# A change to a kernel

A Trainium2 kernel in Tile for eight cores. Each change is traced through the code before it is run; then its result is given, and at the end why.

## The inputs

From the reference program:

~~~python
kernel_name = 'mk_cond_seq_d2_seqx_r4_d7d582'
~~~

The reference program's inputs, by name, type and shape, before any split over the cores:

~~~text
x: bfloat16 [2, 1024, 256]
cond_1024: bfloat16 [2, 256]
L0_cond_W_mod: bfloat16 [256, 1536]
L0_cond_b_mod: bfloat16 [1536]
L0_cond_W_qkv: bfloat16 [256, 3072]
L0_cond_W_out: bfloat16 [1024, 256]
L0_cond_b_out: bfloat16 [256]
L0_cond_W1: bfloat16 [256, 1024]
L0_cond_b1: bfloat16 [1024]
L0_cond_W2: bfloat16 [1024, 256]
L0_cond_b2: bfloat16 [256]
L1_cond_norm_g: bfloat16 [256]
L1_cond_norm_b: bfloat16 [256]
L1_cond_Wq: bfloat16 [256, 256]
L1_cond_bq: bfloat16 [256]
L1_cond_Wk: bfloat16 [256, 256]
L1_cond_bk: bfloat16 [256]
L1_cond_Wv: bfloat16 [256, 256]
L1_cond_bv: bfloat16 [256]
L1_cond_emb_W: bfloat16 [256, 512]
L1_cond_emb_b: bfloat16 [512]
L1_cond_sn_g: bfloat16 [256]
L1_cond_sn_b: bfloat16 [256]
L1_cond_out_W: bfloat16 [256, 256]
L1_cond_out_b: bfloat16 [256]
~~~

## The kernel

This version passes the check below.

~~~python
from contextlib import ExitStack
from concourse import bass, mybir
from concourse.libnrt import get_dma_mask_from_physical, logical_to_physical_core_id
from concourse.masks import make_identity
BF = mybir.dt.bfloat16
F32 = mybir.dt.float32
ALU = mybir.AluOpType
ACTF = mybir.ActivationFunctionType
AX = mybir.AxisListType
ET = mybir.EngineType
GROUP = [list(range(8))]
EPS = 1e-5
SET_LN_EXP, SET_GELU, SET_SILU = 6, 10, 18
THR = 64.0
def input_shard_spec():
    return {"x": ("core_a", None, None), "cond_1024": ("core_a", None)}
def kernel(tc, ins, outs):
    nc = tc.nc
    with ExitStack() as ctx:
        const = ctx.enter_context(tc.sbuf_pool(name="const", bufs=1))
        wk = ctx.enter_context(tc.sbuf_pool(name="wk", bufs=2))
        ctx.enter_context(tc.manual_schedule())
        P = lambda shape, dt, name: const.tile(shape, dt, name=name)
        dma = nc.sync.dma_start
        def load_table(i):
            nc.scalar.add_instruction(mybir.InstLoadActFuncSet(
                name=nc.get_next_instruction_name(), engine=ET.Activation, act_func_set_id=i))
        RB = P([128, 3072], BF, "RB")
        cown = P([128, 256], BF, "cown")
        nc.gpsimd.memset(cown[:], 0.0)
        nc.gpsimd.dma_start(out=cown[0:1, :], in_=ins["cond_1024"][:, :])
        ident = P([128, 128], BF, "ident")
        make_identity(nc, ident[:])
        bm = P([128, 8], F32, "bm")
        nc.gpsimd.memset(bm[:], 1.0)
        nc.gpsimd.affine_select(out=bm[:], in_=bm[:], compare_op=ALU.is_ge, fill=0.0, base=0,
                                pattern=[[-16, 8]], channel_multiplier=1)
        nc.gpsimd.affine_select(out=bm[:], in_=bm[:], compare_op=ALU.is_ge, fill=0.0, base=15,
                                pattern=[[16, 8]], channel_multiplier=-1)
        nc.gpsimd.memset(RB[:], 0.0)
        xt = P([128, 2, 4, 256], BF, "xt")
        xv = ins["x"][0, :, :].rearrange("(g h p) f -> p h g f", p=128, h=2)
        zero = P([128, 512], BF, "zero")
        nc.vector.memset(zero[:], 0.0)
        bmod = P([128, 1536], BF, "bmod")
        nc.vector.memset(bmod[:], 0.0)
        wmod1 = P([128, 2, 512], BF, "wmod1")
        wmod_v = ins["L0_cond_W_mod"][:, :].rearrange("(c p) n -> p c n", p=128)
        wqkv_v = ins["L0_cond_W_qkv"][:, :].rearrange("(c p) n -> p c n", p=128)
        row = lambda name: ins[name][:].rearrange("(a n) -> a n", a=1)
        nc.scalar.dma_start(out=xt[:, 0, 0:2, :], in_=xv[:, 0, 0:2, :])
        dma(out=xt[:, 0, 2:4, :], in_=xv[:, 0, 2:4, :])
        dma(out=wmod1[:], in_=wmod_v[:, :, 0:512])
        nc.scalar.dma_start(out=bmod[0:1, :], in_=row("L0_cond_b_mod"))
        load_table(SET_LN_EXP)
        dma(out=xt[:, 1, :, :], in_=xv[:, 1, :, :])
        pid = nc.sync.partition_id()
        gidx = pid % 4
        wqkv = P([128, 3, 2, 256], BF, "wqkv")
        for s in (1, 0, 2):
            dma(out=wqkv[:, s, :, :], in_=wqkv_v[:, :, bass.ds(gidx * 256 + s * 1024, 256)])
        wmod2 = P([128, 2, 1024], BF, "wmod2")
        dma(out=wmod2[:], in_=wmod_v[:, :, 512:1536])
        bcr = {}
        def load_bc(key, src):
            bcr[key] = P([128, 256], BF, "bc_" + key)
            dma(out=bcr[key][:], in_=src.to_broadcast([128, 256]))
        load_bc("b_gmsa", row("L0_cond_b_mod")[:, 512:768])
        load_bc("b_gmlp", row("L0_cond_b_mod")[:, 1280:1536])
        wout = P([128, 8, 256], BF, "wout")
        dma(out=wout[:], in_=ins["L0_cond_W_out"][:, :].rearrange("(k p) n -> p k n", p=128))
        load_bc("b_out", row("L0_cond_b_out"))
        xown = P([128, 2, 256], BF, "xown")
        dma(out=xown[:], in_=ins["x"][0, bass.ds(gidx * 256, 256), :].rearrange("(h p) f -> p h f", p=128))
        embw = P([128, 2, 512], BF, "embw")
        dma(out=embw[:], in_=ins["L1_cond_emb_W"][:, :].rearrange("(c p) n -> p c n", p=128))
        rows = {}
        off = 0
        for nm, n in (("L1_cond_emb_b", 512), ("L1_cond_norm_g", 256), ("L1_cond_norm_b", 256),
                      ("L1_cond_sn_g", 256), ("L1_cond_sn_b", 256), ("L0_cond_b1", 1024), ("L1_cond_bq", 256),
                      ("L1_cond_bv", 256)):
            rows[nm] = RB[:, off:off + n]
            dma(out=RB[0:1, off:off + n], in_=row(nm))
            off += n
        w1 = P([128, 2, 1024], BF, "w1")
        dma(out=w1[:], in_=ins["L0_cond_W1"][:, :].rearrange("(c p) n -> p c n", p=128))
        load_bc("b2", row("L0_cond_b2"))
        load_bc("gate", ins["cond_1024"][:, :])
        load_bc("out_b", row("L1_cond_out_b"))
        w2 = P([128, 8, 256], BF, "w2")
        dma(out=w2[:], in_=ins["L0_cond_W2"][:, :].rearrange("(k p) n -> p k n", p=128))
        lw = {}
        for nm in ("Wk", "Wv", "Wq", "out_W"):
            lw[nm] = P([128, 2, 256], BF, "l_" + nm)
            dma(out=lw[nm][:], in_=ins["L1_cond_" + nm][:, :].rearrange("(c p) n -> p c n", p=128))
        wall = P([128, 2, 3072], BF, "wall")
        dma(out=wall[:], in_=wqkv_v)
        ones128 = P([128, 128], BF, "ones128")
        nc.vector.memset(ones128[:], 1.0)
        epsc = P([128, 1], F32, "epsc")
        nc.vector.memset(epsc[:], EPS)
        mhalf = P([128, 2], F32, "mhalf")
        nc.vector.memset(mhalf[:], -0.5)
        par = P([128, 2], F32, "par")
        def f_par():
            nc.vector.tensor_reduce(out=par[:], in_=bm[:].rearrange("p (a i) -> p i a", i=2), axis=AX.X, op=ALU.add)
        vv = P([128, 2, 8, 33], BF, "vv")
        nc.gpsimd.memset(vv[:, :, :, 32:33], 1.0)
        ots = [P([128, 8, 128], BF, f"ot{i}") for i in range(4)]
        for t in ots:
            nc.gpsimd.memset(t[:], 0.0)
        ga = [P([128, 8, 256], BF, f"ga{h}") for h in range(2)]
        b4_dve = (nc.vector.partition_id() // 4) * 4
        attn = ExitStack()
        ps = attn.enter_context(tc.psum_pool(name="ps", bufs=2))
        S_ = lambda shape=[128, 1024], dt=F32: ps.tile(shape, dt, name="s", tag="s", bufs=2)
        O_ = lambda: ps.tile([128, 2, 512], F32, name="o", tag="o", bufs=1)
        M_ = lambda shape=[128, 512], dt=F32: ps.tile(shape, dt, name="m", tag="m", bufs=2)
        mm = nc.tensor.matmul
        wu = S_()[:, 0:512]
        def warm(n):
            for _ in range(n):
                mm(wu, lhsT=zero[:, 0:128], rhs=zero[:], start=True, stop=True)
        warm(6)
        pid_pe = nc.tensor.partition_id()
        b4_pe = (pid_pe // 4) * 4
        gidx_pe = pid_pe % 4
        def colmm(out, r, off, first):
            mm(out, lhsT=r[:, off:off + 128], rhs=ones128[:, 0:1], start=first, stop=True, skip_group_check=True)
        xn = P([128, 2, 4, 256], BF, "xn")
        xnT = P([128, 2, 1024], BF, "xnT")
        mv = P([128, 2, 4, 2], F32, "mv")
        rs = P([128, 2, 4], F32, "rs")
        nmr = P([128, 2, 4], F32, "nmr")
        def stats(h, gs):
            st = wk.tile([128, 4, 6], F32, name="st")
            for g in gs:
                nc.vector.bn_stats(out=st[:, g, :], in_=xt[:, h, g, :])
            for g in gs:
                nc.vector.bn_aggr(out=mv[:, h, g, :], in_=st[:, g, :])
        def rstd(h):
            nc.scalar.activation(out=rs[:, h, :], in_=mv[:, h, :, 1], func=ACTF.Ln, bias=epsc[:])
            nc.scalar.activation(out=rs[:, h, :], in_=rs[:, h, :], func=ACTF.Exp, scale=-0.5)
        stats(0, [2, 3])
        stats(0, [0, 1])
        pct = O_()
        pc = pct[:, 0, 0:2]
        for c in range(2):
            colmm(pc[:, c:c + 1], cown, c * 128, c == 0)
        se = wk.tile([128, 2], F32, name="se")
        sc_own = P([128, 2], BF, "sc_own")
        rstd(0)
        stats(1, [0])
        nc.vector.tensor_scalar(out=se[:], in0=pc, scalar1=-1.0, scalar2=80.0, op0=ALU.mult, op1=ALU.min)
        nc.scalar.activation(out=se[:], in_=se[:], func=ACTF.Exp)
        warm(4)
        def neg_mr(h):
            nc.vector.scalar_tensor_tensor(out=nmr[:, h, :], in0=mv[:, h, :, 0], scalar=-1.0, in1=rs[:, h, :],
                                           op0=ALU.mult, op1=ALU.mult)
        def norm_dve(h, g):
            nc.vector.tensor_scalar(out=xn[:, h, g, :], in0=xt[:, h, g, :], scalar1=mv[:, h, g, 0:1],
                                    scalar2=rs[:, h, g:g + 1], op0=ALU.subtract, op1=ALU.mult)
        def norm_act(h, g):
            nc.scalar.activation(out=xn[:, h, g, :], in_=xt[:, h, g, :], func=ACTF.Identity,
                                 scale=rs[:, h, g:g + 1], bias=nmr[:, h, g:g + 1])
        scB = P([128, 2, 128], BF, "scB")
        neg_mr(0)
        norm_act(0, 3)
        norm_dve(0, 0)
        nc.vector.tensor_scalar(out=se[:], in0=se[:], scalar1=1.0, scalar2=None, op0=ALU.add)
        norm_dve(0, 1)
        nc.vector.reciprocal(out=se[:], in_=se[:])
        norm_dve(0, 2)
        nc.vector.tensor_tensor(out=sc_own[:], in0=pc, in1=se[:], op=ALU.mult)
        stats(1, [1])
        pm = pct[:, 1, 0:4]
        for j in range(4):
            colmm(pm[:, j:j + 1], bmod, j * 128, j == 0)
        for j in range(4):
            for c in range(2):
                mm(pm[:, j:j + 1], lhsT=wmod1[:, c, j * 128:(j + 1) * 128], rhs=sc_own[:, c:c + 1],
                   start=False, stop=True, skip_group_check=True)
        modc = P([128, 4], F32, "modc")
        nc.vector.tensor_copy(out=modc[:, 0:2], in_=pm[:, 0:2])
        nc.vector.tensor_scalar(out=modc[:, 2:4], in0=pm[:, 2:4], scalar1=1.0, scalar2=None, op0=ALU.add)
        def transp(h, c, t):
            for g in range(4):
                nc.tensor.transpose(t[:, g * 128:(g + 1) * 128], xn[:, h, g, c * 128:(c + 1) * 128], ident[:])
        def modulate(h, c, t, eng):
            o = xnT[:, c, h * 512:(h + 1) * 512]
            if eng == "d":
                nc.vector.tensor_scalar(out=o, in0=t[:, 0:512], scalar1=modc[:, 2 + c:3 + c], scalar2=modc[:, c:c + 1],
                                        op0=ALU.mult, op1=ALU.add)
            else:
                nc.scalar.activation(out=o, in_=t[:, 0:512], func=ACTF.Identity, scale=modc[:, 2 + c:3 + c],
                                     bias=modc[:, c:c + 1])
        tE = [M_([128, 512], BF), M_([128, 512], BF)]
        for c in range(2):
            transp(0, c, tE[c])
        stats(1, [2])
        def modpart(c, lo, hi, eng):
            o = xnT[:, c, lo:hi]
            if eng == "d":
                nc.vector.tensor_scalar(out=o, in0=tE[c][:, lo:hi], scalar1=modc[:, 2 + c:3 + c],
                                        scalar2=modc[:, c:c + 1], op0=ALU.mult, op1=ALU.add)
            else:
                nc.scalar.activation(out=o, in_=tE[c][:, lo:hi], func=ACTF.Identity, scale=modc[:, 2 + c:3 + c],
                                     bias=modc[:, c:c + 1])
        modpart(0, 0, 512, "d")
        modpart(1, 0, 512, "a")
        stats(1, [3])
        ve = wk.tile([128, 4], F32, name="ve4")
        nc.vector.tensor_scalar(out=ve[:], in0=mv[:, 1, :, 1], scalar1=EPS, scalar2=None, op0=ALU.add)
        nc.gpsimd.tensor_tensor(out=rs[:, 1, :], in0=ve[:], in1=mhalf[:, 0:1].to_broadcast([128, 4]), op=ALU.pow)
        QT = [P([128, 1024], BF, f"QT{p}") for p in range(2)]
        KT = [P([128, 1024], BF, f"KT{p}") for p in range(2)]
        V = P([128, 8, 4, 65], BF, "V")
        nc.gpsimd.memset(V[:, :, :, 64:65], 1.0)
        steps = {}
        def qk(p, s, h, eng="d", part=None):
            key = ("qk", p, s, h)
            if part != 1:
                steps[key] = M_()
            t = steps[key]
            for c in range(2) if part is None else (part,):
                mm(t[:], lhsT=wqkv[:, s, c, p * 128:(p + 1) * 128], rhs=xnT[:, c, h * 512:(h + 1) * 512],
                   start=(c == 0), stop=(c == 1))
            if part == 0:
                return
            dst = (QT if s == 0 else KT)[p][:, h * 512:(h + 1) * 512]
            if eng == "a":
                nc.scalar.copy(out=dst, in_=t[:])
            else:
                nc.vector.tensor_copy(out=dst, in_=t[:])
        def vtile(t2, part=None):
            if part != 1:
                steps[t2] = M_()
            t = steps[t2]
            for i in range(2) if part is None else (part,):
                for c in range(2):
                    mm(t[:, i * 256:(i + 1) * 256], lhsT=xnT[:, c, (t2 * 2 + i) * 128:(t2 * 2 + i + 1) * 128],
                       rhs=wqkv[:, 2, c, :], start=(c == 0), stop=(c == 1))
            if part == 0:
                return
            nc.vector.tensor_copy(out=V[:, t2 * 2:t2 * 2 + 2, :, 0:64],
                                  in_=t[:].rearrange("p (a h d) -> p a h d", a=2, h=4))
        qk(0, 1, 0, "d")
        qk(0, 0, 0, "a")
        vtile(0)
        for g in range(4):
            norm_dve(1, g)
        units = [(h, p, kt) for p in range(2) for h in range(2) for kt in range(8)]
        NU = len(units)
        st_s, st_p = {}, {}
        acc = {}
        OTr = {}
        def emit_s(u):
            h, p, kt = units[u]
            s = S_()
            for e in range(2):
                r = slice(e * 64, (e + 1) * 64)
                mm(s[:, e * 512:(e + 1) * 512], lhsT=KT[p][r, kt * 128:(kt + 1) * 128],
                   rhs=QT[p][r, h * 512:(h + 1) * 512], start=True, stop=True)
            st_s[u] = s
        def emit_exp(u):
            pe = wk.tile([128, 1024], BF, name="pexp", bufs=5)
            nc.scalar.activation(out=pe[:], in_=st_s.pop(u)[:], func=ACTF.Exp, scale=0.125)
            st_p[u] = pe
        def emit_pv(u):
            h, p, kt = units[u]
            if kt == 0:
                acc[(h, p)] = O_()
            o = acc[(h, p)][:, :, 0:260].rearrange("q e (c d) -> q e c d", c=4)
            for e in range(2):
                for c in range(4):
                    mm(o[:, e, c, :], lhsT=st_p[u][:, e * 512 + c * 128:e * 512 + (c + 1) * 128],
                       rhs=V[:, kt, p * 2 + e, :], start=(kt == 0 and c == 0), stop=(kt == 7), skip_group_check=True)
        def emit_norm(hp):
            o = acc.pop(hp)[:, :, 0:260].rearrange("q e (c d) -> q e c d", c=4)
            r = wk.tile([128, 2, 4], F32, name="rsum")
            nc.vector.reciprocal(out=r[:], in_=o[:, :, :, 64])
            on = wk.tile([128, 4, 2, 64], BF, name="on")
            nc.vector.tensor_tensor(out=on[:].rearrange("q c e d -> q e c d"), in0=o[:, :, :, 0:64],
                                    in1=r[:].unsqueeze(3).to_broadcast([128, 2, 4, 64]), op=ALU.mult)
            return on
        def emit_send(hp, on, dve=()):
            t = M_([128, 4, 128], BF)
            for c in range(4):
                nc.tensor.transpose(t[:, c, :], on[:, c, :, :].rearrange("q e d -> q (e d)"), ident[:])
            for f in dve:
                f()
            ot = ots[hp[0] * 2 + hp[1]]
            nc.vector.tensor_copy(out=ot[:, bass.ds(b4_dve, 4), :], in_=t[:])
            d = P([128, 8, 128], BF, f"OTr{hp[0]}{hp[1]}")
            OTr[hp] = d
            with tc.collective(replica_groups=GROUP, shared_outs=[d[:]], sems=1) as cc:
                inc = cc.remote_dma_broadcast_einops(d[:], ot[:], remote_sem=cc.sems[0], rearrange="R p S f -> S p R f")
                cc.wait_inc(cc.sems[0], inc, acquire=[d[:]])
        def f_odd_tr():
            ts = [M_([128, 512], BF) for _ in range(2)]
            for c in range(2):
                transp(1, c, ts[c])
            for c in range(2):
                modulate(1, c, ts[c], "d")
        cols = P([128, 24], F32, "cols")
        colA = P([128, 2], F32, "colA")
        colB = P([128, 2], F32, "colB")
        scm = P([128, 2], F32, "scm")
        colt = {}
        def f_cols0():
            t = M_([128, 12])
            for j in range(4):
                colmm(t[:, j:j + 1], bmod, 768 + j * 128, j == 0)
                for c in range(2):
                    mm(t[:, j:j + 1], lhsT=wmod2[:, c, 256 + j * 128:384 + j * 128], rhs=sc_own[:, c:c + 1],
                       start=False, stop=True, skip_group_check=True)
            for j in range(8):
                colmm(t[:, 4 + j:5 + j], rows["L0_cond_b1"], j * 128, False)
            nc.vector.tensor_copy(out=cols[:, 8:10], in_=t[:, 0:2])
            nc.vector.tensor_scalar(out=scm[:], in0=t[:, 2:4], scalar1=1.0, scalar2=None, op0=ALU.add)
            nc.vector.tensor_copy(out=cols[:, 16:24], in_=t[:, 4:12])
        def f_cols1(t):
            first = True
            for i, nm in enumerate(("L1_cond_norm_g", "L1_cond_norm_b", "L1_cond_sn_g", "L1_cond_sn_b")):
                for c in range(2):
                    colmm(t[:, i * 2 + c:i * 2 + c + 1], rows[nm], c * 128, first)
                    first = False
            for j in range(4):
                colmm(t[:, 8 + j:9 + j], rows["L1_cond_emb_b"], j * 128, False)
                for c in range(2):
                    mm(t[:, 8 + j:9 + j], lhsT=embw[:, c, j * 128:j * 128 + 128], rhs=sc_own[:, c:c + 1],
                       start=False, stop=True, skip_group_check=True)
        def f_cols1_ev(t):
            nc.vector.tensor_copy(out=cols[:, 0:8], in_=t[:, 0:8])
            nc.vector.tensor_copy(out=cols[:, 12:16], in_=t[:, 8:12])
            s1p = wk.tile([128, 2], F32, name="s1p")
            nc.vector.tensor_scalar(out=s1p[:], in0=cols[:, 12:14], scalar1=1.0, scalar2=None, op0=ALU.add)
            nc.vector.tensor_tensor(out=colA[:], in0=s1p[:], in1=cols[:, 4:6], op=ALU.mult)
            nc.vector.tensor_tensor(out=colB[:], in0=s1p[:], in1=cols[:, 6:8], op=ALU.mult)
            nc.vector.tensor_tensor(out=colB[:], in0=colB[:], in1=cols[:, 14:16], op=ALU.add)
        brows = {k: v[:] for k, v in bcr.items()}
        gmr = P([128, 2, 256], BF, "gmrows")
        def f_scB():
            nc.vector.tensor_copy(out=scB[:], in_=sc_own[:].unsqueeze(2).to_broadcast([128, 2, 128]))
        def f_brow(i):
            off, k = ((0, "gmsa"), (768, "gmlp"))[i]
            t = M_([128, 256])
            for c in range(2):
                mm(t[:], lhsT=scB[:, c, :], rhs=wmod2[:, c, off:off + 256], start=(c == 0), stop=(c == 1))
            nc.vector.tensor_tensor(out=gmr[:, i, :], in0=t[:], in1=brows["b_" + k], op=ALU.add)
            brows[k] = gmr[:, i, :]
        def f_memga():
            for t in ga:
                nc.gpsimd.memset(t[:], 0.0)
        woutb = P([128, 8, 256], BF, "woutb")
        w2b = P([128, 8, 256], BF, "w2b")
        owb = P([128, 2, 256], BF, "owb")
        res0 = P([128, 2, 256], F32, "res0")
        gb2 = P([128, 256], F32, "gb2")
        gob = P([128, 256], F32, "gob")
        def f_fold_wout(q):
            sl = slice(q * 4, q * 4 + 4)
            nc.vector.tensor_tensor(out=woutb[:, sl, :], in0=wout[:, sl, :],
                                    in1=brows["gmsa"].unsqueeze(1).to_broadcast([128, 4, 256]), op=ALU.mult)
        def f_fold_w2(q):
            sl = slice(q * 4, q * 4 + 4)
            nc.vector.tensor_tensor(out=w2b[:, sl, :], in0=w2[:, sl, :],
                                    in1=brows["gmlp"].unsqueeze(1).to_broadcast([128, 4, 256]), op=ALU.mult)
        def f_res():
            tmp = wk.tile([128, 256], F32, name="gbo")
            nc.gpsimd.tensor_tensor(out=tmp[:], in0=brows["gmsa"], in1=brows["b_out"], op=ALU.mult)
            nc.gpsimd.tensor_tensor(out=res0[:], in0=xown[:], in1=tmp[:].unsqueeze(1).to_broadcast([128, 2, 256]),
                                    op=ALU.add)
            nc.gpsimd.tensor_tensor(out=gb2[:], in0=brows["gmlp"], in1=brows["b2"], op=ALU.mult)
        def f_fold_ow():
            nc.gpsimd.tensor_tensor(out=owb[:], in0=lw["out_W"][:],
                                    in1=brows["gate"].unsqueeze(1).to_broadcast([128, 2, 256]), op=ALU.mult)
            nc.gpsimd.tensor_tensor(out=gob[:], in0=brows["gate"], in1=brows["out_b"], op=ALU.mult)
        x1 = P([128, 2, 256], F32, "x1")
        x2 = P([128, 2, 256], F32, "x2")
        res1 = P([128, 2, 256], F32, "res1")
        res2 = P([128, 2, 256], F32, "res2")
        hT = P([128, 2, 2, 128], BF, "hT")
        gT = P([128, 2, 8, 128], BF, "gT")
        lnv = {}
        def outproj(h, t, ps_=(0, 1)):
            for p in ps_:
                for g in range(4):
                    mm(t[:, 0:256], lhsT=OTr[(h, p)][:, bass.ds(b4_pe + g, 1), :].rearrange("p a j -> p (a j)"),
                       rhs=woutb[:, g * 2 + p, :], start=(p == 0 and g == 0), stop=(p == 1 and g == 3))
        def ln_stats(key, srcs, eng="a"):
            n = len(srcs)
            st = wk.tile([128, n, 6], F32, name="lst", bufs=4)
            m = wk.tile([128, n, 2], F32, name="lmv", bufs=4)
            r = wk.tile([128, n], F32, name="lrs", bufs=4)
            for i, src in enumerate(srcs):
                nc.vector.bn_stats(out=st[:, i, :], in_=src)
            for i in range(n):
                nc.vector.bn_aggr(out=m[:, i, :], in_=st[:, i, :])
            lnv[key] = (m, r)
            if eng == "p":
                ve = wk.tile([128, n], F32, name="lve", bufs=4)
                nc.vector.tensor_scalar(out=ve[:], in0=m[:, :, 1], scalar1=EPS, scalar2=None, op0=ALU.add)
                nc.gpsimd.tensor_tensor(out=r[:], in0=ve[:], in1=mhalf[:, 0:n], op=ALU.pow)
        def ln_rstd(key):
            m, r = lnv[key]
            nc.scalar.activation(out=r[:], in_=m[:, :, 1], func=ACTF.Ln, bias=epsc[:])
            nc.scalar.activation(out=r[:], in_=r[:], func=ACTF.Exp, scale=-0.5)
        def ln_apply(key, src, i=0):
            m, r = lnv[key]
            o = wk.tile([128, 256], BF, name="lno", bufs=4)
            nc.vector.tensor_scalar(out=o[:], in0=src, scalar1=m[:, i, 0:1], scalar2=r[:, i:i + 1], op0=ALU.subtract,
                                    op1=ALU.mult)
            return o
        def transpose2(o, t):
            for c in range(2):
                nc.tensor.transpose(t[:, c, :], o[:, c * 128:(c + 1) * 128], ident[:])
        def evac2(dst, t, sc, sh):
            for c in range(2):
                nc.vector.tensor_scalar(out=dst[:, c, :], in0=t[:, c, :], scalar1=sc[:, c:c + 1],
                                        scalar2=sh[:, c:c + 1], op0=ALU.mult, op1=ALU.add)
        def ff1_bias(t, half):
            for i in range(4):
                k = half * 4 + i
                mm(t[:, i * 128:(i + 1) * 128], lhsT=rows["L0_cond_b1"][:, k * 128:(k + 1) * 128], rhs=ones128[:],
                   start=(i == 0), stop=False, skip_group_check=True)
        def ff1(t, half, h, fresh=False):
            for i in range(4):
                k = half * 4 + i
                for c in range(2):
                    mm(t[:, i * 128:(i + 1) * 128], lhsT=w1[:, c, k * 128:(k + 1) * 128], rhs=hT[:, h, c, :],
                       start=(fresh and c == 0), stop=(c == 1), skip_group_check=True)
        ind = P([128, 2], BF, "ind")
        nc.gpsimd.memset(ind[:], 0.0)
        for e in range(2):
            nc.gpsimd.memset(ind[e * 64:(e + 1) * 64, e:e + 1], 1.0)
        okc = P([128, 1], BF, "okc")
        nc.gpsimd.memset(okc[:], 0.0)
        sq = {}
        gt = {}
        def g_sq(s, p):
            sq[(s, p)] = P([128, 1024], BF, f"sq{s}{p}")
            src = (QT if s == 0 else KT)[p]
            nc.gpsimd.tensor_tensor(out=sq[(s, p)][:], in0=src[:], in1=src[:], op=ALU.mult)
        def g_mm(s, p):
            if "t" not in gt:
                gt["t"] = M_([128, 2, 2, 2, 8])
            for c in range(8):
                mm(gt["t"][:, s, p, :, c], lhsT=sq[(s, p)][:, c * 128:(c + 1) * 128], rhs=ind[:],
                   start=(s == 0 and p == 0 and c == 0), stop=True, skip_group_check=True)
        def g_red():
            gt["n"] = wk.tile([128, 2, 4], BF, name="gn")
            nc.vector.tensor_reduce(out=gt["n"][:].rearrange("q s a -> q (s a)"),
                                    in_=gt["t"][:].rearrange("q s p e c -> q (s p e) c"), axis=AX.X, op=ALU.max)
        def g_tr():
            t = M_([128, 2, 128], BF)
            for s in range(2):
                nc.tensor.transpose(t[0:4, s, :], gt["n"][:, s, :], ident[:])
            m = wk.tile([4, 2], F32, name="gmx")
            nc.vector.tensor_reduce(out=m[:], in_=t[0:4, :, :], axis=AX.X, op=ALU.max)
            nc.vector.tensor_tensor(out=m[:, 0:1], in0=m[:, 0:1], in1=m[:, 1:2], op=ALU.mult)
            nc.vector.tensor_scalar(out=okc[0:4, :], in0=m[:, 0:1], scalar1=(8 * THR) ** 2, scalar2=None, op0=ALU.is_le)
        fl = P([128, 1], F32, "fl")
        fg = P([128, 8, 1], F32, "fg")
        slowi = P([128, 1], mybir.dt.int32, "slowi")
        def g_send():
            t = M_([128, 1])
            mm(t[:], lhsT=ones128[:], rhs=okc[:], start=True, stop=True)
            nc.vector.tensor_copy(out=fl[:], in_=t[:])
            with tc.collective(replica_groups=GROUP, shared_outs=[fg[:]], sems=1) as cc:
                inc = cc.remote_dma_broadcast_einops(fg[:], fl[:], remote_sem=cc.sems[0], repeat="R p f -> S p R f")
                cc.wait_inc(cc.sems[0], inc, acquire=[fg[:]])
        def g_flag():
            c = wk.tile([128, 1], F32, name="gct")
            nc.vector.tensor_reduce(out=c[:], in_=fg[:, :, 0], axis=AX.X, op=ALU.add)
            nc.vector.tensor_scalar(out=slowi[:], in0=c[:], scalar1=31.5, scalar2=None, op0=ALU.is_lt)
        def g_load():
            gt["rv"] = nc.values_load(slowi[0:1, 0:1], engines=(ET.PE, ET.Activation, ET.DVE, ET.Pool, ET.SP), min_val=0,
                                      max_val=1, skip_runtime_bounds_check_because="written as 0 or 1 by a comparison")
        def safe_attention():
            load_table(SET_LN_EXP)
            res = P([128, 2, 8, 128], BF, "slow")
            with tc.For_i(0, 8, 1) as hp:
                tq = M_([128, 2, 128])
                for h in range(2):
                    for c in range(2):
                        mm(tq[:, h, :], lhsT=wall[:, c, bass.ds(hp * 128, 128)],
                           rhs=xnT[:, c, bass.ds(gidx_pe * 128 + h * 512, 128)], start=(c == 0), stop=(c == 1))
                q2 = wk.tile([128, 2, 128], BF, name="q2")
                nc.vector.tensor_copy(out=q2[:], in_=tq[:])
                tk = S_()
                for n in range(2):
                    for c in range(2):
                        mm(tk[:, n * 512:(n + 1) * 512], lhsT=wall[:, c, bass.ds(hp * 128 + 1024, 128)],
                           rhs=xnT[:, c, n * 512:(n + 1) * 512], start=(c == 0), stop=(c == 1))
                k2 = wk.tile([128, 1024], BF, name="k2", bufs=1)
                nc.vector.tensor_copy(out=k2[:], in_=tk[:])
                tv = S_()
                for n in range(8):
                    for c in range(2):
                        mm(tv[:, n * 128:(n + 1) * 128], lhsT=xnT[:, c, n * 128:(n + 1) * 128],
                           rhs=wall[:, c, bass.ds(hp * 128 + 2048, 128)], start=(c == 0), stop=(c == 1))
                v2 = wk.tile([128, 8, 128], BF, name="v2", bufs=1)
                nc.vector.tensor_copy(out=v2[:].rearrange("q a b -> q (a b)"), in_=tv[:])
                for h in range(2):
                    on2 = wk.tile([128, 128], BF, name="on2")
                    for e in range(2):
                        r = slice(e * 64, (e + 1) * 64)
                        s = S_()
                        for n in range(2):
                            mm(s[:, n * 512:(n + 1) * 512], lhsT=q2[r, h, :], rhs=k2[r, n * 512:(n + 1) * 512],
                               start=True, stop=True)
                        nm = wk.tile([128, 2], F32, name="snm")
                        nc.vector.tensor_reduce(out=nm[:, 0:1], in_=s[:], axis=AX.X, op=ALU.max)
                        nc.vector.tensor_scalar(out=nm[:, 0:1], in0=nm[:, 0:1], scalar1=-0.125, scalar2=None, op0=ALU.mult)
                        pr = wk.tile([128, 1024], BF, name="pexp", bufs=5)
                        nc.scalar.activation(out=pr[:], in_=s[:], func=ACTF.Exp, scale=0.125, bias=nm[:, 0:1],
                                             accum_out=nm[:, 1:2])
                        tt = S_([128, 8, 128], BF)
                        for n in range(8):
                            nc.tensor.transpose(tt[:, n, :], pr[:, n * 128:(n + 1) * 128], ident[:])
                        pT = wk.tile([128, 8, 128], BF, name="pT2", bufs=1)
                        nc.vector.tensor_copy(out=pT[:], in_=tt[:])
                        to = M_([128, 64])
                        for n in range(8):
                            mm(to[:], lhsT=pT[:, n, :], rhs=v2[:, n, r], start=(n == 0), stop=(n == 7))
                        nc.vector.reciprocal(out=nm[:, 1:2], in_=nm[:, 1:2])
                        nc.vector.tensor_scalar(out=on2[:, r], in0=to[:], scalar1=nm[:, 1:2], scalar2=None, op0=ALU.mult)
                    to = M_([128, 128], BF)
                    nc.tensor.transpose(to[:], on2[:], ident[:])
                    nc.vector.tensor_copy(out=res[:, h, bass.ds(hp, 1), :].rearrange("q a b -> q (a b)"), in_=to[:])
            rv = res[:].rearrange("q h (g p) t -> q h p g t", p=2)
            for h in range(2):
                for p in range(2):
                    nc.vector.tensor_copy(out=OTr[(h, p)][:, bass.ds(b4_dve, 4), :], in_=rv[:, h, p, :, :])
            po = M_([128, 256])
            outproj(0, po)
            nc.vector.tensor_tensor(out=x1[:, 0, :], in0=po[:], in1=res0[:, 0, :], op=ALU.add)
            ln_stats("l2_0s", [x1[:, 0, :]])
            ln_rstd("l2_0s")
            o = ln_apply("l2_0s", x1[:, 0, :])
            t = M_([128, 2, 128], BF)
            transpose2(o, t)
            evac2(hT[:, 0, :, :], t, scm, cols[:, 8:10])
            load_table(SET_GELU)
        t0 = {}
        def f_t0_op(p):
            if p == 0:
                t0["po"] = M_([128, 256])
            outproj(0, t0["po"], (p,))
            if p == 1:
                nc.vector.tensor_tensor(out=x1[:, 0, :], in0=t0["po"][:], in1=res0[:, 0, :], op=ALU.add)
                ln_stats("l2_0", [x1[:, 0, :]], "p")
        def f_t0_apply():
            t0["o"] = ln_apply("l2_0", x1[:, 0, :])
        fill = {u: [] for u in range(NU + 1)}
        post = {u: [] for u in range(NU + 1)}
        fill[0] = [f_odd_tr]
        fill[1] = [lambda: qk(0, 1, 1), lambda: vtile(1)]
        fill[3] = [lambda: vtile(2, 0)]
        fill[4] = [lambda: vtile(2, 1), lambda: qk(0, 0, 1, "d", 0)]
        fill[5] = [lambda: qk(0, 0, 1, "d", 1), lambda: vtile(3, 0)]
        fill[6] = [lambda: vtile(3, 1), f_par]
        fill[7] = [f_scB, lambda: g_sq(0, 0), lambda: g_sq(1, 0)]
        fill[9] = [lambda: qk(1, 1, 0)]
        fill[11] = [lambda: qk(1, 0, 0, "d", 0)]
        fill[12] = [lambda: qk(1, 0, 0, "d", 1)]
        fill[13] = [lambda: qk(1, 1, 1, "d", 0), f_memga]
        fill[14] = [lambda: qk(1, 1, 1, "d", 1)]
        fill[15] = [lambda: f_brow(0), lambda: g_sq(1, 1)]
        fill[17] = [lambda: qk(1, 0, 1), lambda: g_sq(0, 1)]
        fill[19] = [lambda: f_brow(1), lambda: f_fold_wout(0)]
        fill[20] = [f_cols0, lambda: f_fold_wout(1)]
        fill[21] = [f_res, f_fold_ow]
        fill[22] = [lambda: g_mm(0, 0), lambda: g_mm(1, 0), lambda: g_mm(1, 1), lambda: g_mm(0, 1), g_red]
        fill[23] = [g_tr]
        fill[24] = [g_send, lambda: f_fold_w2(0)]
        fill[27] = [lambda: f_fold_w2(1)]
        fill[25] = [lambda: f_t0_op(0)]
        fill[29] = [g_flag]
        fill[30] = [g_load]
        fill[31] = [lambda: f_t0_op(1)]
        pv_at = {1: [], 2: [0], 3: [1, 2]}
        emit_s(0)
        pend = None
        for u in range(NU + 1):
            if u + 1 < NU:
                emit_s(u + 1)
            if u < NU:
                emit_exp(u)
            new = None
            pre = u == 1 or (u % 8 == 1 and u > 1)
            if pre:
                for f in fill[u]:
                    f()
            for v in pv_at.get(u, [u - 1] if u else []):
                h, p, kt = units[v]
                emit_pv(v)
                if kt == 7:
                    new = ((h, p), emit_norm((h, p)))
            if pend is not None and u % 8 == 2:
                emit_send(*pend)
                pend = None
            if new is not None:
                pend = new
            for f in fill[u] if not pre else ():
                f()
        load_table(SET_GELU)
        colt = S_()
        f_cols1(colt)
        def t0_head():
            f_t0_apply()
            transpose2(t0["o"], t0t)
            for c in range(2):
                nc.scalar.activation(out=hT[:, 0, c, :], in_=t0t[:, c, :], func=ACTF.Identity, scale=scm[:, c:c + 1],
                                     bias=cols[:, 8 + c:9 + c])
        t0t = M_([128, 2, 128], BF)
        emit_send(*pend, dve=[t0_head])
        f_cols1_ev(colt)
        with tc.If(gt["rv"] > 0, preferred_fallthrough_block=False):
            safe_attention()
        pf0 = S_()
        for half in range(2):
            ff1_bias(pf0[:, half * 512:(half + 1) * 512], half)
            ff1(pf0[:, half * 512:(half + 1) * 512], half, 0)
        nc.scalar.activation(out=gT[:, 0, :, :].rearrange("p a b -> p (a b)"), in_=pf0[:], func=ACTF.Gelu)
        load_table(SET_LN_EXP)
        nc.gpsimd.tensor_tensor(out=res1[:, 0, :], in0=x1[:, 0, :], in1=gb2[:], op=ALU.add)
        attn.close()
        tp = ctx.enter_context(tc.psum_pool(name="tp", bufs=1, reuse_waits="tile"))
        T_ = lambda shape=[128, 512], dt=F32: tp.tile(shape, dt, name="t", tag="t", bufs=7)
        wt = tp.tile([128, 512], F32, name="wt", tag="wt", bufs=1)
        def warm2(n):
            for _ in range(n):
                mm(wt[:], lhsT=zero[:, 0:128], rhs=zero[:], start=True, stop=True)
        def ff2(h, t, ks=range(8)):
            for k in ks:
                mm(t[:], lhsT=gT[:, h, k, :], rhs=w2b[:, k, :], start=(k == 0), stop=(k == 7))
        xT2 = P([128, 2, 2, 128], BF, "xT2")
        ek = P([128, 2, 256], BF, "ek")
        qn = P([128, 2, 256], BF, "qn")
        qT = P([128, 2, 2, 128], BF, "qT")
        cx = P([128, 2, 2, 18], F32, "cx")
        gx = P([128, 2, 8, 36], F32, "gx")
        def l3_tr(h):
            o = ln_apply(f"l3_{h}", x2[:, h, :])
            t = T_([128, 2, 128], BF)
            transpose2(o, t)
            return t
        def l3_ev(h, t):
            evac2(xT2[:, h, :, :], t, cols[:, 0:2], cols[:, 2:4])
        def k_mm(h):
            pk = T_([128, 2, 128])
            for o in range(2):
                for c in range(2):
                    mm(pk[:, o, :], lhsT=lw["Wk"][:, c, o * 128:(o + 1) * 128], rhs=xT2[:, h, c, :],
                       start=(c == 0), stop=(c == 1))
            return pk
        def k_max(h, pk):
            nm = wk.tile([128, 2], BF, name="nm")
            nc.vector.tensor_reduce(out=nm[:], in_=pk[:], axis=AX.X, op=ALU.max, negate=True)
            dg = wk.tile([128, 2, 128], BF, name="dg")
            nc.vector.tensor_tensor(out=dg[:], in0=ident[:].unsqueeze(1).to_broadcast([128, 2, 128]),
                                    in1=nm[:].unsqueeze(2).to_broadcast([128, 2, 128]), op=ALU.mult)
            nc.vector.tensor_copy(out=cx[:, h, :, 17], in_=nm[:])
            return dg
        def kv_mm(h):
            pkt, pvt = T_([128, 256]), T_([128, 256])
            for c in range(2):
                mm(pkt[:], lhsT=xT2[:, h, c, :], rhs=lw["Wk"][:, c, :], start=(c == 0), stop=False,
                   skip_group_check=True)
            for c in range(2):
                mm(pvt[:], lhsT=xT2[:, h, c, :], rhs=lw["Wv"][:, c, :], start=(c == 0), stop=(c == 1))
            return pkt, pvt
        def k_shift(pkt, dg):
            for o in range(2):
                mm(pkt[:, o * 128:(o + 1) * 128], lhsT=ones128[:], rhs=dg[:, o, :], start=False, stop=(o == 1),
                   skip_group_check=True)
        def v_copy(h, t):
            nc.vector.tensor_copy(out=vv[:, h, :, 0:32], in_=t[:].rearrange("p (a n) -> p a n", a=8))
        def ctx_mm(h):
            t = T_([128, 2, 33])
            for o in range(2):
                for j in range(4):
                    mm(t[j * 32:(j + 1) * 32, o, :], lhsT=ek[:, h, o * 128 + j * 32:o * 128 + (j + 1) * 32],
                       rhs=vv[:, h, o * 4 + j, :], start=(o == 0), stop=True, skip_group_check=True)
            return t
        def ctx_pack(h, t):
            tmp = wk.tile([128, 2, 16], F32, name="cxm")
            nc.vector.tensor_scalar(out=tmp[:], in0=t[:, :, 16:32], scalar1=par[:, 1:2], scalar2=None, op0=ALU.mult)
            nc.vector.tensor_copy(out=cx[:, h, :, 16:17], in_=t[:, :, 32:33])
            nc.vector.scalar_tensor_tensor(out=cx[:, h, :, 0:16], in0=t[:, :, 0:16], scalar=par[:, 0:1], in1=tmp[:],
                                           op0=ALU.mult, op1=ALU.add)
        def ctx_send(h):
            with tc.collective(replica_groups=GROUP, shared_outs=[gx[:, h, :, :]], sems=1) as cc:
                inc = cc.remote_dma_broadcast_einops(gx[:, h, :, :], cx[:, h, :, :].rearrange("p o n -> p (o n)"),
                                                     remote_sem=cc.sems[0], repeat="R p f -> S p R f")
                cc.wait_inc(cc.sems[0], inc, acquire=[gx[:, h, :, :]])
        def q_mm(h):
            t = T_([128, 256])
            mm(t[:], lhsT=ones128[:], rhs=rows["L1_cond_bq"], start=True, stop=False)
            for c in range(2):
                mm(t[:], lhsT=xT2[:, h, c, :], rhs=lw["Wq"][:, c, :], start=False, stop=(c == 1))
            return t
        bc16 = lambda t: t[:].unsqueeze(2).to_broadcast([128, 16, 16])
        def q_sub(t):
            qm = wk.tile([128, 16], F32, name="qm")
            qs = wk.tile([128, 256], F32, name="qs")
            v3 = t[:].rearrange("p (h d) -> p h d", h=16)
            nc.vector.tensor_reduce(out=qm[:], in_=v3, axis=AX.X, op=ALU.max)
            nc.vector.tensor_tensor(out=qs[:].rearrange("p (h d) -> p h d", h=16), in0=v3, in1=bc16(qm), op=ALU.subtract)
            return qs
        def q_fin(h, qs):
            qd = wk.tile([128, 16], F32, name="qd")
            s3 = qs[:].rearrange("p (h d) -> p h d", h=16)
            nc.vector.tensor_reduce(out=qd[:], in_=s3, axis=AX.X, op=ALU.add)
            nc.vector.reciprocal(out=qd[:], in_=qd[:])
            nc.vector.tensor_tensor(out=qn[:, h, :].rearrange("p (h d) -> p h d", h=16), in0=s3, in1=bc16(qd), op=ALU.mult)
        def q_tr(h):
            t = T_([128, 2, 128], BF)
            transpose2(qn[:, h, :], t)
            nc.vector.tensor_copy(out=qT[:, h, :, :], in_=t[:])
        po1 = T_([128, 256])
        outproj(1, po1, (0,))
        pf = [T_([128, 512]) for _ in range(2)]
        for half in range(2):
            ff1_bias(pf[half], half)
        py0 = T_([128, 256])
        ff2(0, py0)
        nc.vector.tensor_tensor(out=x2[:, 0, :], in0=py0[:], in1=res1[:, 0, :], op=ALU.add)
        ln_stats("l3_0", [x2[:, 0, :]])
        ln_rstd("l3_0")
        warm2(2)
        outproj(1, po1, (1,))
        nc.vector.tensor_tensor(out=x1[:, 1, :], in0=po1[:], in1=res0[:, 1, :], op=ALU.add)
        ln_stats("l2_1", [x1[:, 1, :]])
        ln_rstd("l2_1")
        load_table(SET_GELU)
        nc.gpsimd.tensor_tensor(out=res1[:, 1, :], in0=x1[:, 1, :], in1=gb2[:], op=ALU.add)
        nc.gpsimd.tensor_tensor(out=res2[:, 0, :], in0=x2[:, 0, :], in1=gob[:], op=ALU.add)
        warm2(2)
        t30 = l3_tr(0)
        warm2(2)
        o = ln_apply("l2_1", x1[:, 1, :])
        t = T_([128, 2, 128], BF)
        transpose2(o, t)
        evac2(hT[:, 1, :, :], t, scm, cols[:, 8:10])
        l3_ev(0, t30)
        warm2(2)
        for half in range(2):
            ff1(pf[half], half, 1)
            nc.scalar.activation(out=gT[:, 1, half * 4:half * 4 + 4, :].rearrange("p a b -> p (a b)"), in_=pf[half][:],
                                 func=ACTF.Gelu)
        load_table(SET_LN_EXP)
        pk0 = k_mm(0)
        dg0 = k_max(0, pk0)
        py1 = T_([128, 256])
        ff2(1, py1, range(0, 4))
        pkt0, pvt0 = kv_mm(0)
        ff2(1, py1, range(4, 8))
        k_shift(pkt0, dg0)
        v_copy(0, pvt0)
        nc.scalar.activation(out=ek[:, 0, :], in_=pkt0[:], func=ACTF.Exp)
        pq0 = q_mm(0)
        nc.vector.tensor_tensor(out=x2[:, 1, :], in0=py1[:], in1=res1[:, 1, :], op=ALU.add)
        ln_stats("l3_1", [x2[:, 1, :]])
        ln_rstd("l3_1")
        nc.gpsimd.tensor_tensor(out=res2[:, 1, :], in0=x2[:, 1, :], in1=gob[:], op=ALU.add)
        qs0 = q_sub(pq0)
        cp0 = ctx_mm(0)
        warm2(4)
        t31 = l3_tr(1)
        ctx_pack(0, cp0)
        ctx_send(0)
        nc.scalar.activation(out=qs0[:], in_=qs0[:], func=ACTF.Exp)
        l3_ev(1, t31)
        warm2(1)
        pk1 = k_mm(1)
        dg1 = k_max(1, pk1)
        pkt1, pvt1 = kv_mm(1)
        k_shift(pkt1, dg1)
        nc.scalar.activation(out=ek[:, 1, :], in_=pkt1[:], func=ACTF.Exp)
        v_copy(1, pvt1)
        pq1 = q_mm(1)
        cp1 = ctx_mm(1)
        ctx_pack(1, cp1)
        ctx_send(1)
        qs1 = q_sub(pq1)
        nc.scalar.activation(out=qs1[:], in_=qs1[:], func=ACTF.Exp)
        q_fin(0, qs0)
        q_fin(1, qs1)
        q_tr(0)
        q_tr(1)
        pyy = [T_([128, 256]) for _ in range(2)]
        for h in range(2):
            mm(pyy[h][:], lhsT=ones128[:], rhs=rows["L1_cond_bv"], start=True, stop=False, skip_group_check=True)
        gxv = gx[:].rearrange("p t r (o n) -> p t r o n", o=2)
        b4 = bass.ds(b4_dve, 4)
        gm = wk.tile([128, 2], F32, name="gm")
        gm2 = wk.tile([128, 2, 2], F32, name="gm2")
        for h in range(2):
            nc.vector.tensor_reduce(out=gm2[:, h, :], in_=gxv[:, h, b4, :, 17].rearrange("p r o -> p o r"), axis=AX.X,
                                    op=ALU.min)
        nc.vector.tensor_tensor(out=gm[:], in0=gm2[:, 0, :], in1=gm2[:, 1, :], op=ALU.min)
        wr = wk.tile([128, 2, 4, 2], F32, name="wr")
        for h in range(2):
            nc.vector.tensor_tensor(out=wr[:, h, :, :], in0=gm[:].unsqueeze(1).to_broadcast([128, 4, 2]),
                                    in1=gxv[:, h, b4, :, 17], op=ALU.subtract)
        nc.scalar.activation(out=wr[:], in_=wr[:], func=ACTF.Exp)
        wx = wk.tile([128, 2, 17, 8], F32, name="wx")
        for h in range(2):
            nc.vector.tensor_tensor(out=wx[:, :, :, h * 4:(h + 1) * 4].rearrange("p o n r -> p r o n"),
                                    in0=gxv[:, h, b4, :, 0:17],
                                    in1=wr[:, h, :, :].unsqueeze(3).to_broadcast([128, 4, 2, 17]), op=ALU.mult)
        cs = wk.tile([128, 2, 17], F32, name="cs")
        nc.vector.tensor_reduce(out=cs[:], in_=wx[:], axis=AX.X, op=ALU.add)
        rc = wk.tile([128, 2], F32, name="rc")
        nc.vector.reciprocal(out=rc[:], in_=cs[:, :, 16])
        BD = P([128, 2, 8, 16], BF, "BD")
        for o in range(2):
            nc.vector.scalar_tensor_tensor(out=BD[:, o, :, :], in0=cs[:, o, 0:16].unsqueeze(1).to_broadcast([128, 8, 16]),
                                           scalar=rc[:, o:o + 1], in1=bm[:].unsqueeze(2).to_broadcast([128, 8, 16]),
                                           op0=ALU.mult, op1=ALU.mult)
        for h in range(2):
            for o in range(2):
                mm(pyy[h][:, o * 128:(o + 1) * 128], lhsT=qT[:, h, o, :], rhs=BD[:, o, :, :].rearrange("p h l -> p (h l)"),
                   start=False, stop=(o == 1), skip_group_check=True)
        tY = T_([128, 2, 2, 128], BF)
        ln_stats("l4", [pyy[0][:], pyy[1][:]])
        ln_rstd("l4")
        load_table(SET_SILU)
        for h in range(2):
            o = ln_apply("l4", pyy[h][:], h)
            for c in range(2):
                nc.tensor.transpose(tY[:, c, h, :], o[:, c * 128:(c + 1) * 128], ident[:])
        sT = P([128, 2, 2, 128], BF, "sT")
        for c in range(2):
            nc.scalar.activation(out=sT[:, c, :, :], in_=tY[:, c, :, :], func=ACTF.Silu, scale=colA[:, c:c + 1],
                                 bias=colB[:, c:c + 1])
        og = P([128, 2, 256], BF, "og")
        outv = outs[0][:, :, :].rearrange("b (g h p) f -> h p (b g) f", p=128, h=2)
        pz = [T_([128, 256]) for _ in range(2)]
        for h in range(2):
            for c in range(2):
                mm(pz[h][:], lhsT=sT[:, c, h, :], rhs=owb[:, c, :], start=(c == 0), stop=(c == 1))
            nc.vector.tensor_tensor(out=og[:, h, :], in0=pz[h][:], in1=res2[:, h, :], op=ALU.add)
        with tc.collective(replica_groups=GROUP, shared_outs=[ga[0][:], ga[1][:]], sems=2) as cc:
            for arm in tc.SwitchCoreId([ET.Pool], n=128):
                me = arm.logical % 8
                base = arm.logical - me
                dst = logical_to_physical_core_id(base)
                src = logical_to_physical_core_id(arm.logical)
                mask = get_dma_mask_from_physical(src, dst)
                for h in range(2):
                    cc.remote_dma(ga[h][:, me, :], og[:, h, :], remote_sem=cc.sems[h], pid=dst % 8,
                                  routing_id=arm.pa.rid, dma_engine_mask=mask)
                if me == 0:
                    n = sum(bin(get_dma_mask_from_physical(logical_to_physical_core_id(base + r), dst)).count("1")
                            for r in range(8))
                    for h in range(2):
                        cc.wait_inc(cc.sems[h], n, acquire=[ga[h][:]])
        for h in range(2):
            (nc.sync if h else nc.scalar).dma_start(out=outv[h], in_=ga[h][:])
~~~

## The check

Each version is built for the chip and then run in the instruction-level simulator with its race detector on. The run must end, and the outputs must be finite and agree with the reference within bounds. A version can fail by a data race, a semaphore race, a deadlock, NaN or inf, wrong values, a read of memory that it has not written, or a refusal by the build. The simulator fills memory that was never written with NaN and refuses most reads of bytes that still belong to an earlier tile. Tile gives a tile its slot at its first write; tiles of one tag take their slots in the order in which the code first writes them, while other ready work may be reordered; a deadlock over slots is found when the kernel is built.

## Change 1, to the kernel above

~~~diff
--- before.py
+++ after.py
@@ -366,16 +366,17 @@
             sl = slice(q * 4, q * 4 + 4)
             nc.vector.tensor_tensor(out=w2b[:, sl, :], in0=w2[:, sl, :],
                                     in1=brows["gmlp"].unsqueeze(1).to_broadcast([128, 4, 256]), op=ALU.mult)
-        def f_res():
+        def f_resA():
             tmp = wk.tile([128, 256], F32, name="gbo")
             nc.gpsimd.tensor_tensor(out=tmp[:], in0=brows["gmsa"], in1=brows["b_out"], op=ALU.mult)
             nc.gpsimd.tensor_tensor(out=res0[:], in0=xown[:], in1=tmp[:].unsqueeze(1).to_broadcast([128, 2, 256]),
                                     op=ALU.add)
+        def f_resB():
             nc.gpsimd.tensor_tensor(out=gb2[:], in0=brows["gmlp"], in1=brows["b2"], op=ALU.mult)
+            nc.gpsimd.tensor_tensor(out=gob[:], in0=brows["gate"], in1=brows["out_b"], op=ALU.mult)
         def f_fold_ow():
             nc.gpsimd.tensor_tensor(out=owb[:], in0=lw["out_W"][:],
                                     in1=brows["gate"].unsqueeze(1).to_broadcast([128, 2, 256]), op=ALU.mult)
-            nc.gpsimd.tensor_tensor(out=gob[:], in0=brows["gate"], in1=brows["out_b"], op=ALU.mult)
         x1 = P([128, 2, 256], F32, "x1")
         x2 = P([128, 2, 256], F32, "x2")
         res1 = P([128, 2, 256], F32, "res1")
@@ -568,18 +569,20 @@
         fill[13] = [lambda: qk(1, 1, 1, "d", 0), f_memga]
         fill[14] = [lambda: qk(1, 1, 1, "d", 1)]
         fill[15] = [lambda: f_brow(0), lambda: g_sq(1, 1)]
+        fill[16] = [f_resA]
         fill[17] = [lambda: qk(1, 0, 1), lambda: g_sq(0, 1)]
-        fill[19] = [lambda: f_brow(1), lambda: f_fold_wout(0)]
-        fill[20] = [f_cols0, lambda: f_fold_wout(1)]
-        fill[21] = [f_res, f_fold_ow]
-        fill[22] = [lambda: g_mm(0, 0), lambda: g_mm(1, 0), lambda: g_mm(1, 1), lambda: g_mm(0, 1), g_red]
-        fill[23] = [g_tr]
-        fill[24] = [g_send, lambda: f_fold_w2(0)]
-        fill[27] = [lambda: f_fold_w2(1)]
-        fill[25] = [lambda: f_t0_op(0)]
-        fill[29] = [g_flag]
-        fill[30] = [g_load]
-        fill[31] = [lambda: f_t0_op(1)]
+        fill[18] = [lambda: f_brow(1), lambda: f_fold_wout(0)]
+        fill[19] = [f_cols0, lambda: f_fold_wout(1)]
+        fill[20] = [lambda: g_mm(0, 0), lambda: g_mm(1, 0)]
+        fill[21] = [lambda: g_mm(1, 1), lambda: g_mm(0, 1), g_red]
+        fill[22] = [g_tr]
+        fill[23] = [g_send]
+        fill[24] = [lambda: f_fold_w2(0)]
+        fill[26] = [lambda: f_fold_w2(1)]
+        fill[27] = [lambda: f_t0_op(0), f_resB]
+        fill[28] = [g_flag]
+        fill[29] = [g_load]
+        fill[30] = [lambda: f_t0_op(1)]
         pv_at = {1: [], 2: [0], 3: [1, 2]}
         emit_s(0)
         pend = None
@@ -598,7 +601,7 @@
                 emit_pv(v)
                 if kt == 7:
                     new = ((h, p), emit_norm((h, p)))
-            if pend is not None and u % 8 == 2:
+            if pend is not None and u % 8 == 1:
                 emit_send(*pend)
                 pend = None
             if new is not None:
@@ -606,26 +609,34 @@
             for f in fill[u] if not pre else ():
                 f()
         load_table(SET_GELU)
-        colt = S_()
+        colt = M_()
+        wa = S_()
+        def warma(n, t=wa):
+            for _ in range(n):
+                mm(t[:, 0:512], lhsT=zero[:, 0:128], rhs=zero[:], start=True, stop=True)
         f_cols1(colt)
+        warma(1)
         def t0_head():
             f_t0_apply()
             transpose2(t0["o"], t0t)
             for c in range(2):
                 nc.scalar.activation(out=hT[:, 0, c, :], in_=t0t[:, c, :], func=ACTF.Identity, scale=scm[:, c:c + 1],
                                      bias=cols[:, 8 + c:9 + c])
-        t0t = M_([128, 2, 128], BF)
+        t0t = ps.tile([128, 2, 128], BF, name="o", tag="o", bufs=1)
         emit_send(*pend, dve=[t0_head])
         f_cols1_ev(colt)
+        warma(1)
         with tc.If(gt["rv"] > 0, preferred_fallthrough_block=False):
             safe_attention()
         pf0 = S_()
+        warma(1, pf0)
         for half in range(2):
             ff1_bias(pf0[:, half * 512:(half + 1) * 512], half)
             ff1(pf0[:, half * 512:(half + 1) * 512], half, 0)
         nc.scalar.activation(out=gT[:, 0, :, :].rearrange("p a b -> p (a b)"), in_=pf0[:], func=ACTF.Gelu)
         load_table(SET_LN_EXP)
         nc.gpsimd.tensor_tensor(out=res1[:, 0, :], in0=x1[:, 0, :], in1=gb2[:], op=ALU.add)
+        f_fold_ow()
         attn.close()
         tp = ctx.enter_context(tc.psum_pool(name="tp", bufs=1, reuse_waits="tile"))
         T_ = lambda shape=[128, 512], dt=F32: tp.tile(shape, dt, name="t", tag="t", bufs=7)
@@ -642,9 +653,9 @@
         qT = P([128, 2, 2, 128], BF, "qT")
         cx = P([128, 2, 2, 18], F32, "cx")
         gx = P([128, 2, 8, 36], F32, "gx")
-        def l3_tr(h):
+        def l3_tr(h, t=None):
             o = ln_apply(f"l3_{h}", x2[:, h, :])
-            t = T_([128, 2, 128], BF)
+            t = t or T_([128, 2, 128], BF)
             transpose2(o, t)
             return t
         def l3_ev(h, t):
@@ -721,11 +732,15 @@
             transpose2(qn[:, h, :], t)
             nc.vector.tensor_copy(out=qT[:, h, :, :], in_=t[:])
         po1 = T_([128, 256])
+        pf = [T_([128, 512])]
+        t30 = T_([128, 2, 128], BF)
+        t21 = T_([128, 2, 128], BF)
+        pf.append(T_([128, 512]))
+        py0 = T_([128, 256])
         outproj(1, po1, (0,))
-        pf = [T_([128, 512]) for _ in range(2)]
         for half in range(2):
             ff1_bias(pf[half], half)
-        py0 = T_([128, 256])
+        warm2(2)
         ff2(0, py0)
         nc.vector.tensor_tensor(out=x2[:, 0, :], in0=py0[:], in1=res1[:, 0, :], op=ALU.add)
         ln_stats("l3_0", [x2[:, 0, :]])
@@ -739,12 +754,11 @@
         nc.gpsimd.tensor_tensor(out=res1[:, 1, :], in0=x1[:, 1, :], in1=gb2[:], op=ALU.add)
         nc.gpsimd.tensor_tensor(out=res2[:, 0, :], in0=x2[:, 0, :], in1=gob[:], op=ALU.add)
         warm2(2)
-        t30 = l3_tr(0)
+        l3_tr(0, t30)
         warm2(2)
         o = ln_apply("l2_1", x1[:, 1, :])
-        t = T_([128, 2, 128], BF)
-        transpose2(o, t)
-        evac2(hT[:, 1, :, :], t, scm, cols[:, 8:10])
+        transpose2(o, t21)
+        evac2(hT[:, 1, :, :], t21, scm, cols[:, 8:10])
         l3_ev(0, t30)
         warm2(2)
         for half in range(2):
~~~

### Trace

1. The hunks, in order.
   - `f_res` splits into `f_resA` (`gbo`, `res0`) and `f_resB` (`gb2`, `gob`). `f_fold_ow` keeps only `owb`.
   - The `fill` table moves: `f_resA` to 16, `f_brow(1)` and the first wout fold to 18, `f_cols0` and the second to 19, `g_mm` to 20 and 21, `g_tr` 22, `g_send` 23, w2 folds 24 and 26, `f_t0_op` 27 and 30, `g_flag` 28, `g_load` 29.
   - `emit_send` fires at `u % 8 == 1`.
   - `colt` moves to tag `m`, a new `wa` takes tag `s`, `t0t` moves to tag `o`, and `warma` writes `wa` and `pf0`. `f_fold_ow` is called after the `If`.
   - `l3_tr` takes an optional tile. `po1`, `pf`, `t30`, `t21` and `py0` are named earlier, and a `warm2(2)` precedes `ff2(0, py0)`.

2. Does each moved fill step find its operands under their names? `f_resA` at 16 reads `brows["gmsa"]`; `f_brow(0)` at 15 does `brows[k] = gmr[:, i, :]`, so the key exists, and `b_out` and `xown` are loaded at the start. `f_resB` at 27 reads `gmlp`, set by `f_brow(1)` at 18; `gate`, `out_b` and `b2` are loaded rows. The wout folds at 18 and 19 precede `f_t0_op(0)` at 27, which reads `woutb`. `f_fold_w2` at 24 and 26 follows `f_brow(1)`. All operands of the moved Pool work are SBUF tiles, legal for GpSimd. Closed.

3. Does the safety flag chain keep its order? `g_mm` needs `sq`: (0,0) and (1,0) at 7, (1,1) at 15, (0,1) at 17 after `qk(1, 0, 1)` completes `QT[1]`. Trips 20 and 21 run (0,0), (1,0), then (1,1), (0,1), so `start=(s == 0 and p == 0 and c == 0)` is still the first matmul in the bank. No later `start` clears the bits of that bank, and every column is written once. `g_red` 21, `g_tr` 22, `g_send` 23, `g_flag` 28, `g_load` 29 stay in producer order.

4. Is `emit_send` still reached for every pair with the new condition? By hand: u=1 has `pend` None. At u=8, `emit_pv(7)` sets `new`, and `pend` becomes ((0,0), on). At u=9 `pre` runs `qk(1,1,0)`, then `emit_pv(8)`, then the send. At u=16 and 17 the same happens for (1,0), since units go p outer, h inner and key h first. At u=25 it is (0,1). At u=32 `new` is (1,1), 32 % 8 is 0, and the call after the loop sends it. Four sends; none is lost.

   Correction on the key at u=16: `units` lists h inside p and `hp` is `(h, p)`, so units 8–15 give (1,0) and 16–23 give (0,1), as stated. `f_t0_op(0)` reads `OTr[(0,0)]`, sent at 9, and `f_t0_op(1)` at 30 reads `OTr[(0,1)]`, sent at 25. Both dictionary entries exist.

5. Could the shifted collectives wait on each other across cores? Their order is sends at 9 and 17, flag at 23, send at 25, final send: the same on all cores and unconditional. Each uses its own destination (`OTr..`, `fg`) and its own `sems=1`, and sends precede the reads that wait on them (DVE at 28, PE at 27 and 30). No receiver must pass a later wait before its own earlier send. No cycle.

6. Tag `m` (2 slots) in the late loop. `gt["t"]` is live over 20–21 with no other `m` tile in between. The send at 25 uses one slot and releases it at its `tensor_copy`. `t0["po"]` is live from 27 to 30; fills 28 and 29 take no `m` tile. After the loop `colt` takes one slot and the last `emit_send` tile the other; `po` was released by the `x1` add in `f_t0_op(1)`. Does that second tile depend on something needing a third slot? `t0_head` runs before its copy, but `t0t` is no longer tag `m`. Closed by `t0t = ps.tile([128, 2, 128], BF, name="o", tag="o", bufs=1)`.

7. Tag `o` has one slot. `acc[(1,1)]` holds it until `emit_norm` at u=32, whose reciprocal and `tensor_tensor` are its last reads. They come before the `on` that `emit_send` transposes, and DVE reaches them without needing `t0t`. Then `transpose2(t0["o"], t0t)` writes 512 bytes per partition into the 4 KiB slot. The transposes write bf16 output into a BF tile, unit step, even runs, aligned, which is the form the Trainium skill gives as landing at its own addresses. ScalarE reads both halves into `hT`. No cycle, no unwritten read.

8. Tag `s` (2 slots). `wa` waits for the Exp reading unit 30's or 31's tile; ScalarE needs nothing from `wa`. It is written by two `warma(1)` calls and never read; its last accessor precedes the `If`. Banks: `s` 2×2, `o` 2, `m` 2, total 8, unchanged.

9. `warma(1, pf0)` leaves zeros with bits set in the first bank of `pf0`. Does `ff1` then accumulate wrongly? `ff1_bias(pf0[:, 0:512], 0)` with i=0 has `start=True`, which per the Trainium skill's PSUM page clears the bits of the whole 2 KiB bank over the written quadrants; i=1..3 find clear bits and overwrite, and `ff1` adds. Bank two gets its own `start` at half 1. The values stand. Even an add onto the zeros would give the same sum.

10. `f_cols1(colt)` on an `m` tile: 12 columns of one bank, only the first `colmm` with `start`. `f_cols1_ev` reads columns 0–11, all written, and runs before the `If`, so `cols` is ready for all later users. `cols[:, 8:10]` and `scm` for `t0_head` come from `f_cols0` at 19.

11. `f_fold_ow` now sits after the `If` on Pool; `owb` is first read by the last `pz` matmuls. `gob` moved out to 27 and is read by the `res2` adds later. Written before read in both cases.

12. Pool `tp`: 7 `t` slots and `wt`. Slots come at first write: po1, pf[0], pf[1], py0, then t30, t21: six. `pk0` makes seven. `py1` needs an eighth: `po1` and `py0` have by then been read by the `x1` and `x2` adds, and both adds depend only on earlier work. Even counting at the `tile()` call, the six named are within seven. `warm2(2)` before `ff2` may wait on an old bank, but every user of the old pool is already issued, `Gelu` on `pf0` included, so it ends.

13. `t = t or T_(...)`: does it keep `t30`? It depends on the truth value of a tile object, and the class is not printed. An ordinary object is true; the printed lines show nothing that makes it false. Then `l3_tr(0, t30)` writes both halves and `l3_ev(0, t30)` reads them. `l3_tr(1)` allocates as before. `t21` is written by `transpose2(o, t21)` before `evac2`. This remains the one small open point.

14. Weighing: data order, slot order and PSUM bits all close. The riskiest new access is `t0t` in the single `o` slot, closed by `emit_norm` reading `acc` ahead of it; next is `warma` into `pf0`, closed by the `start` in `ff1_bias`. The forecast is that the version passes.

Verdict before the run: it passes the check (chance of passing: 88 in 100).

### Result

The version passed the check.

## Why change 1 passed

A near version deadlocked:

~~~text
concourse.bass_interp.DeadlockException: Deadlock detected!
Tile s_1064 (needed by I-1042, BassTileConditionalBlock from kernel.py::630) is waiting for a slot of tag 's' (without tag= or offset=, a tile's tag is its name) of pool 'ps' (bufs=2); only 1 of that tag's slots is held (by s_993), but this control-flow block can't start until as many are free as its body uses.
If the tiles on a line above must be live at the same time, raise bufs= for their tag or give some of them another tag.
Core 0, ins I-1247, InstMatmult from kernel.py::617 deadlocked waiting for instruction I-1042, BassTileConditionalBlock from kernel.py::630 to start in instruction I-1247
[cut]
~~~

From that version to this one:

~~~diff
--- before.py
+++ after.py
@@ -610,10 +610,9 @@
                 f()
         load_table(SET_GELU)
-        colt = S_()
-        pf0 = S_()
-        wa = colt[:, 512:1024]
-        def warma(n):
+        colt = M_()
+        wa = S_()
+        def warma(n, t=wa):
             for _ in range(n):
-                mm(wa, lhsT=zero[:, 0:128], rhs=zero[:], start=True, stop=True)
+                mm(t[:, 0:512], lhsT=zero[:, 0:128], rhs=zero[:], start=True, stop=True)
         f_cols1(colt)
         warma(1)
@@ -624,5 +623,5 @@
                 nc.scalar.activation(out=hT[:, 0, c, :], in_=t0t[:, c, :], func=ACTF.Identity, scale=scm[:, c:c + 1],
                                      bias=cols[:, 8 + c:9 + c])
-        t0t = M_([128, 2, 128], BF)
+        t0t = ps.tile([128, 2, 128], BF, name="o", tag="o", bufs=1)
         emit_send(*pend, dve=[t0_head])
         f_cols1_ev(colt)
@@ -630,5 +629,6 @@
         with tc.If(gt["rv"] > 0, preferred_fallthrough_block=False):
             safe_attention()
-        warma(1)
+        pf0 = S_()
+        warma(1, pf0)
         for half in range(2):
             ff1_bias(pf0[:, half * 512:(half + 1) * 512], half)
~~~

The likeliest break was the slots of tag `s` at the `tc.If`. `safe_attention` uses `tk`, `tv`, `s` and `tt` from that tag, and the near version's message gives the rule: the block "can't start until as many are free as its body uses", with `bufs=2`.

In the near version `wa` was `colt[:, 512:1024]`, a slice of an `s` tile. `pf0 = S_()` stood ahead of the `If`, but its first write, in `ff1_bias`, came after it, so `pf0` held no slot at the block, which fits the message's count of one held slot. `warma(1)` after the `If` wrote that tile again, so its slot (likely the held `s_993`) could not be released before the block, while the block waited for both slots. The matmul named in the message, I-1247 from `warma`, likely that later call, waited in turn for the block to start.

Here `wa = S_()` is its own tile with its last write before the `If`. `pf0 = S_()` and its first write, `warma(1, pf0)`, come after it. No `s` tile is live across the block, so both slots can free. `colt` sits in tag `m` and is read out by `f_cols1_ev` before the block. `t0t` moves to tag `o`, which the body never uses, and leaves tag `m` to `colt` and the tile of the last `emit_send`.

On a chip. No chip run of this version is shown, and a pass in the simulator leaves that open.

The trace in hindsight. Step 8 decided it with "its last accessor precedes the `If`", but it never stated that the block needs all the `s` slots its body uses; step 14 ranked `t0t` first instead.

Step 5: "Their order is sends at 9 and 17, flag at 23, send at 25, final send" is right, but "No receiver must pass a later wait" treats `wait_inc` as executing; it holds no engine itself, and later accesses to the acquired buffers wait.

Step 9: "leaves zeros with bits set" is right, and `start=(i == 0)` resets them.

Step 13 rested on a guess about a tile's truth value; the passing build and run settle that doubt.

Step 1 counts `po1` among the tiles named earlier; its line does not move, and only `outproj(1, po1, (0,))` now stands after the other names.

To carry over. When tiles are added or moved around a Tile conditional, check for each tag its body uses that no tile written or read on both sides holds a slot the body needs.
